# Residual stack of RNN, state-space, LSTM and output layers, chunk by chunk

A Trainium2 kernel in raw Bass, and a series of changes to it. Each change is traced through the code, then its result is given.

The kernel walks 1024 time steps of four sequences in 32 chunks of 32 steps, as a software pipeline: while chunk i runs the RNN, chunk i - 1 is in the state-space layer, chunk i - 2 in the LSTM and chunk i - 3 in the output layer. The tensor engine does the matmuls into eight PSUM banks, the vector engine does transposes, sums, cell updates and the scan, ACT does the activations, gpsimd copies inputs and adds residuals, and SP issues most of the loads and the output stores. The hidden states of the RNN and the LSTM are kept as fp16 high and low parts, and each step goes from matmul through transpose, reduction and tanh back to the state. Semaphores are kept in two sets that alternate by chunk. In each chunk SP waits for four engines on `arrive`, clears the previous chunk's set, and raises `go`, which each of the four awaits before it enters the next chunk.

## The inputs

The reference program's inputs, by name, type and shape:

~~~text
x: float32 [4, 1024, 512]
cond_1024: float32 [4, 512]
L0_cond_Wx: float32 [512, 512]
L0_cond_Wh: float32 [512, 512]
L0_cond_b: float32 [512]
L1_cond_conv_b: float32 [512]
L1_cond_Wp: float32 [512, 128]
L1_cond_bp: float32 [128]
L1_cond_Ws: float32 [512, 64]
L1_cond_bs: float32 [64]
L1_cond_A_log: float32 [64]
L1_cond_dt_log: float32 [64]
L1_cond_Wo: float32 [64, 512]
L1_cond_bo: float32 [512]
L2_cond_Wx: float32 [512, 2048]
L2_cond_Wh: float32 [512, 2048]
L2_cond_b: float32 [2048]
L3_cond_base_layer: float32 [512, 512]
L3_cond_w1: float32 [512, 512]
L3_cond_b1: float32 [512]
L3_cond_w2: float32 [512, 8192]
L3_cond_b2: float32 [8192]
L3_cond_ln_g: float32 [512]
L3_cond_ln_b: float32 [512]
~~~

## The kernel

This version passes the check below. Parts that the changes do not touch are left out, as marked.

~~~python
import numpy as np
import concourse.bass as bass
from concourse import mybir
from contextlib import ExitStack
F32 = mybir.dt.float32
F16 = mybir.dt.float16
U32 = mybir.dt.uint32
ALU = mybir.AluOpType
ACT = mybir.ActivationFunctionType
AX = mybir.AxisListType
RMAX = bass.bass_isa.ReduceOp.max
P = 128
NB, T, D = 4, 1024, 512
CT = 32
NCH = T // CT
TOK = NB * CT
KB = D // P
QC = 32
NQ = P // QC
G = 4
GB = G * KB
NS = 64
TAPS = 4
RANK = 8
LN_EPS = 1e-5
H_SCALE = 4096.0
R_SCALE = 8192.0
NH = 2
HB = KB // NH
HG = G * HB
HW = HG * QC
RW = KB * QC
LO = 16
XS = 2 * LO
PIECES = [(a, a + 4) for a in range(0, CT, 4)]
# ... lines 36 to 38 left out
WQ = W2C // NQ
DP = WQ // RANK
W2BUFS = 3
VROWS = 56
XT_STEP = 4
HALO_STEP = 14
OUT_STEPS = [5, 11, 28, 29]
OUT_FREE_STEP = 8
SSM_MMS = [("u", TAPS - 1, b) for b in range(KB)] + [(c, k, b) for c in "BC" for k in range(TAPS) for b in range(KB)]
SSM_CUTS = [0, 9, 18, 27, 36]
EXP_STEP = 2
SERIES_STEP = 3
CT_STEP = 5
L0_STEPS = [6, 7, 8, 10]
X1_STEP = 6
WO_STEP = 9
X2_STEP = 10
HOLD_STEPS = [30, 31]
HS = CT * NB // 2
HT = HS // 2
LOG1P = (1.9999999998028126, 0.66666679307440023, 0.39998690902876916, 0.28620722106320493, 0.21393250697162652, 0.24413067815745709)
ARRIVE_STEP = 20
L2_STEP = 12
W1_STEP = 1
GELU_STEP = 2
W2_STEPS = [5 + -(-5 * q // 4) for q in range(W2N)]
LMAX_STEP = 5
LMAX_W = 1024
LMAX_N = KB * G * D // LMAX_W
LSCALE_STEP = LMAX_STEP + LMAX_N
LSPLIT_STEP = LSCALE_STEP + 3
H0_STEPS = [LSPLIT_STEP + G * (k + 1) for k in range(KB)]
WPK_STEP = 3
CB_STEP = 9
SSM_PREP_STEP = CT - 1
LAYER_STEP = CT
FIRST_HOLD = 6
def chunk_work(i):
    return dict(rnn=0 <= i < NCH, l0=i >= 0 and i + 1 < NCH, l0_after=i >= 0 and i + 2 < NCH, mid=1 <= i <= NCH,
                lstm=2 <= i <= NCH + 1, out=3 <= i <= NCH + 2)
FIRST_FULL, LAST_FULL = 4, NCH - 3
assert (LAST_FULL + 1 - FIRST_FULL) % 2 == 0
HEAD = list(range(0, FIRST_FULL))
TAIL = list(range(LAST_FULL + 1, NCH + 3))
def resid_stack_kernel(nc, x, cond, l0_Wx, l0_Wh, l0_b, conv_b, Wp, bp, Ws, bs, A_log, dt_log, Wo, bo,
                       l2_Wx, l2_Wh, l2_b, base, w1, b1, w2, b2, ln_g, ln_b, out):
    ctx = ExitStack()
    with ctx:
        def sb(name, shape, dt=F32):
            return ctx.enter_context(nc.sbuf_tensor(name, shape, dt))
        def pb(name):
            return ctx.enter_context(nc.psum_tensor(name, [P, 512], F32))
        def sem(name):
            return ctx.enter_context(nc.semaphore(name))
        stage = sb("stage", [P, 3 * 2048])
        def reuse(at):
            return stage[:, at * KB * TOK:(at + 1) * KB * TOK]
        whl = sb("lstm_Wh_parts", [P, KB, NH, 2, NQ, HW], F16)
# ... lines 97 to 129 left out
        def hidden(v):
            return v.rearrange("p (b t n) -> p b t n", b=KB, t=CT)
        HALO = TAPS - 1
# ... lines 133 to 149 left out
        prod = [sb(f"lstm_ig_fc{h}", [P, 2, HB * NB]) for h in range(NH)]
        o_s = [sb(f"lstm_o_scaled{h}", [P, HB * NB]) for h in range(NH)]
        tc = [sb(f"lstm_tanh_c{h}", [P, HB * NB]) for h in range(NH)]
        zabs, zmax, ez, den, rden, sr, qr, bt, ct, drive, pol_a, pol_b, st_ = [
            stage[:, 3 * 512 + HS * q:3 * 512 + HS * (q + 1)] for q in range(13)]
        wpk = stage[:, 6 * 512:10 * 512].rearrange("p (k b c) -> p k b c", k=TAPS, b=KB)
        wo2 = stage[:, 10 * 512:11 * 512]
        y = stage[:, 11 * 512:11 * 512 + TOK].rearrange("p (t n) -> p t n", n=NB)
        states = st_.rearrange("p (t n) -> p t n", n=2)
        st0 = sb("state0", [P, 2])
        spw = sb("softplus_work", [P, 9, 2])
        whl32 = wxl
        xl_flat = [t[:, :, :, :].rearrange("p t g n -> p (t g n)") for t in xl]
        w1s = xl_flat[1].rearrange("p (k n) -> p k n", k=KB)
        w2s = [layer[:, q, :, :].rearrange("p k d -> p (k d)") for q in range(W2BUFS)]
        whr32 = layer[:, W2BUFS - 1, :, :]
# ... lines 166 to 174 left out
        psL0, psL1, psR, psOut, psX, psS, psA, psB = [pb(n) for n in
            ("ps_lstm0", "ps_lstm1", "ps_rnn", "ps_out", "ps_x", "ps_ssm", "ps_lstm_in_a", "ps_lstm_in_b")]
        psL = (psL0, psL1)
        arg_r = psR[:, RW:RW + KB * NB].rearrange("p (g n) -> p g n", n=NB)
        arg = [psL0[:, HW + h * HG * NB:HW + (h + 1) * HG * NB].rearrange("p (g n) -> p g n", n=NB) for h in range(NH)]
        psI = (psA, psB)
        d_rnnw, d_rnnx, d_x0, d_rows, d_crow, d_lstmw, d_w1, d_wx, d_ssm, d_xab, d_base, d_b2 = [sem(n) for n in
            ("d_rnnw", "d_rnnx", "d_x0", "d_rows", "d_crow", "d_lstmw", "d_w1", "d_wx", "d_ssm", "d_xab", "d_base", "d_b2")]
        d_w2 = [sem(f"d_w2_{q}") for q in range(W2BUFS)]
        q_id, q_vec, q_cleared = [sem(n) for n in ("q_id", "vec_chain", "cleared")]
        (rows_mm, x0_mm, x0_t, xr0_mm, rmax, rmax_all, r_scaled, r_hi, r_split, rnn_h0_mm, ln_var, ln_std, ln_rows, ln_mm, ln_t,
         w1_mm, hm_t, hm_ready, w2_mm, xw_ready, lmax_s, lmax_all, l_scaled, l_src, l_hi, l_split, lstm_h0_mm, ab_exp,
         ssm_consts, layer_mm, layer_ready, wpk_ready, cb_mm, cb_ready, lmax_row, lmax_top) = [sem(n) for n in (
# ... lines 188 to 190 left out
            "layer_mm", "layer_ready", "wpk_ready", "cb_mm", "cb_ready", "lstm_max_row", "lstm_max_top")]
        arrive = sem("engines_arrived")
        x_arrived = sem("x_arrived")
        go = {e: sem(f"go_{e}") for e in ("pe", "act", "vec", "pool")}
        names = [f"{n}{h}" for h in range(NH) for n in ("lstm_mm", "lstm_summed", "lstm_gated", "lstm_cell", "lstm_tanhc",
                                                        "lstm_h_ready", "lstm_in_ready")]
        names += ["rnn_mm", "rnn_x_filled", "rnn_summed", "rnn_tanh", "rnn_h_ready", "vec_done", "pool_done", "act_done",
                  "xT_mm", "xT_ready", "l0_mm", "l0_ready", "b_mm", "c_mm", "exp_ready", "ct_ready", "y_ready", "wo_mm",
                  "x2_ready", "l2_mm", "l2_ready", "out_mm", "out_ready", "out_stored", "x1_ready", "x3_ready", "next_x_arrived"]
        sets = [{n: sem(f"{n}_{e}") for n in names} for e in range(2)]
        set_range = []
        for e in range(2):
            nums = sorted(s.num for s in sets[e].values())
            assert nums == list(range(nums[0], nums[0] + len(nums)))
            set_range.append(range(nums[0], nums[-1] + 1))
        block = ctx.enter_context(nc.Block())
        def rows(w):
            return w.rearrange("(k p) n -> p k n", p=P)
        def pipeline(eng, body):
            for i in HEAD:
                body(i, i % 2, i, chunk_work(i), chunk_work(i - 1))
            with nc.Fori(FIRST_FULL, LAST_FULL, 2, engines=[eng.engine], hint_back_edge=True, head_slot={eng.engine: 0}) as i:
                for h in range(2):
                    body(i + h, (FIRST_FULL + h) % 2, None, chunk_work(FIRST_FULL + h), chunk_work(FIRST_FULL + 1))
            for i in TAIL:
                body(i, i % 2, i, chunk_work(i), chunk_work(i - 1))
        def next_chunk(eng, name):
            eng.wait_ge(go[name], 1)
            eng.sem_clear(go[name])
        @block.sync
        def _(sp):
            x_v = x.rearrange("n (i t) d -> i n t d", t=CT)
            out_v = out.rearrange("n (i t) d -> i n t d", t=CT)
            def load_w2(q):
                g, k = q // KB, q % KB
                sp.dma_start(w2s[q % W2BUFS], w2[P * k:P * (k + 1), W2C * g:W2C * (g + 1)]).then_inc(d_w2[q % W2BUFS], 16)
            sp.dma_start(xrow[:, :], x_v[0]).then_inc(d_x0, 16)
            sp.dma_start(whr32, rows(l0_Wh)).then_inc(d_rnnw, 16)
            sp.dma_start(wxr[:, :, :], rows(l0_Wx)).then_inc(d_rnnx, 16)
            sp.wait_ge(d_rows, 16 * 12)
            sp.dma_start(w1s, rows(w1)).then_inc(d_w1, 16)
            sp.dma_start(wp[:, :, :], rows(Wp)).then_inc(d_ssm, 16)
            sp.dma_start(ws[:, :, :], rows(Ws)).then_inc(d_ssm, 16)
            for h in range(2):
                sp.dma_start(wo2[NS * h:NS * (h + 1), :], Wo[:, :]).then_inc(d_ssm, 16)
            sp.dma_start(whl32[:, :, :], rows(l2_Wh)).then_inc(d_lstmw, 16)
            for q in range(W2BUFS - 1):
                load_w2(q)
            def body(i, par, known, w, p):
                S, S_last = sets[par], sets[1 - par]
                if known == 1:
                    sp.wait_ge(l_split, NH * KB * G)
                    sp.wait_ge(lstm_h0_mm, KB)
                    sp.dma_start(wxl[:, :, :], rows(l2_Wx)).then_inc(d_wx, 16)
                if w["l0_after"]:
                    sp.wait_ge(S["xT_mm"], 1)
                    sp.dma_start(xrow[:, :], x_v[i + 2]).then_inc(S["next_x_arrived"], 16)
                if known == 0:
                    sp.wait_ge(r_split, KB)
                    sp.wait_ge(rnn_h0_mm, 1)
                    for q in range(W2BUFS - 1, W2N):
                        if q >= W2BUFS:
                            sp.wait_ge(w2_mm, q - W2BUFS + 1)
                        load_w2(q)
                    sp.dma_start(baseI, rows(base)).then_inc(d_base, 16)
                    sp.wait_ge(w1_mm, 1)
                    for e, dst in ((0, xab[:, :, :]), (1, xbb)):
                        sp.wait_ge(xw_ready, W2G // 2 * (e + 1))
                        for q in range(NQ):
                            for n in range(NB):
                                sp.dma_start(dst[:, n, :].rearrange("r (a q d) -> r a q d", q=NQ, d=DP)[:, :, q, :],
                                             xw[QC * q + n:QC * q + n + 1, e, :, :, :]).then_inc(d_xab, 16)
                if p["out"]:
                    sp.wait_ge(S_last["out_stored"], 16 * NB)
                sp.wait_ge(arrive, 4)
                sp.sem_clear(set_range[1 - par])
                sp.sem_clear(arrive)
                for e in go.values():
                    sp.sem_inc(e, 1)
                if w["out"]:
                    sp.wait_ge(S["out_ready"], 1)
                    for n in range(NB):
                        sp.dma_start(out_v[i - 3, n], orow[CT * n:CT * (n + 1), :]).then_inc(S["out_stored"], 16)
            pipeline(sp, body)
            sp.wait_ge(sets[TAIL[-1] % 2]["out_stored"], 16 * NB)
        @block.gpsimd
        def _(pool):
            nc.gpsimd.memset(ident[:, :], 0.0).then_inc(q_id, 1)
            pool.wait_ge(q_id, 1)
            nc.gpsimd.affine_select(out=ident[:, :], in_=ident[:, :], compare_op=ALU.not_equal, fill=1.0, base=0,
                                    pattern=[[-1, P]], channel_multiplier=1).then_inc(q_id, 1)
            pool.wait_ge(q_id, 2)
            nc.gpsimd.memset(y, 0.0).then_inc(q_id, 1)
            pool.wait_ge(q_id, 3)
            pool.wait_ge(rmax, 1)
            nc.gpsimd.partition_all_reduce(wmaxa[:, 0:1], wmax[:, 0:1], P, RMAX).then_inc(rmax_all, 1)
            def body(_i, par, known, w, p):
                S, S_last = sets[par], sets[1 - par]
                n = [0]
                def step(ins):
                    n[0] += 1
                    ins.then_inc(S["pool_done"], 1)
                    pool.wait_ge(S["pool_done"], n[0])
                Q = nc.gpsimd
                def fill(s):
                    for h in range(NH):
                        if s >= 2:
                            pool.wait_ge(S[f"lstm_summed{h}"], s - 1)
                        elif p["lstm"]:
                            pool.wait_ge(S_last[f"lstm_summed{h}"], CT - 1 + s)
                        Q.tensor_copy(tr[h][s % 2][:, :, XS:XS + NB],
                                      xl[par][:, s, h * HG:(h + 1) * HG, :]).then_inc(S[f"lstm_in_ready{h}"], 1)
                def fill_rnn(s):
                    if s >= 2:
                        pool.wait_ge(S["rnn_summed"], s - 1)
                    else:
                        if p["rnn"]:
                            pool.wait_ge(S_last["rnn_summed"], CT - 1 + s)
                        if s == 0 and p["l0"]:
                            pool.wait_ge(S_last["l0_ready"], KB)
                        if s == 0 and known == 0:
                            pool.wait_ge(x0_t, 1 + KB)
                    Q.tensor_copy(tr_r[s % 2][:, :, XS:XS + NB], xr[par][:, :, s, :]).then_inc(S["rnn_x_filled"], 1)
                def x1_piece(a, z, par=par, S=S):
                    pool.wait_ge(S["rnn_tanh"], z)
                    Q.tensor_tensor(x1T[par][:, :, HALO + a:HALO + z, :], xT[par][:, :, a:z, :], hr[:, :, a:z, :], ALU.add
                                    ).then_inc(S["x1_ready"], 1)
                def x3_piece(a, z, par=par, S=S):
                    for h in range(NH):
                        pool.wait_ge(S[f"lstm_h_ready{h}"], z)
                    Q.tensor_tensor(x3s[par][:, :, a:z, :], x2s[par][:, :, a:z, :], hl[:, :, a:z, :], ALU.add
                                    ).then_inc(S["x3_ready"], 1)
                if w["lstm"]:
                    pool.wait_ge(S_last["l2_ready"], GB)
                if w["rnn"]:
                    fill_rnn(0)
# ... lines 327 to 355 left out
        def _(act):
# ... lines 357 to 376 left out
            act.dma_start(xrow[:, :], x.rearrange("n (i t) d -> i n t d", t=CT)[1]).then_inc(x_arrived, 16)
            nc.scalar.activation(stat[:, 6:7], stat[:, 2:3], ACT.Tanh).then_inc(ln_std, 1)
            act.wait_ge(r_scaled, 1)
            for k in range(KB):
                nc.scalar.activation(whr[:, k, 0, :, :].rearrange("p j (b c) -> p j b c", b=KB),
                                     whr32[:, k, :].rearrange("p (b j c) -> p j b c", b=KB, c=QC),
                                     ACT.Identity, scale=wscale[:, 0:1]).then_inc(r_hi, 1)
            act.wait_ge(r_scaled, 2)
            for m in range(KB):
                act.wait_ge(xr0_mm, m // 2 + 1)
                nc.scalar.activation(xr[0][:, m, :, :], (psA, psB)[m // 2][:, TOK * m:TOK * (m + 1)].rearrange("p (t n) -> p t n", n=NB),
                                     ACT.Identity, bias=b_rsc[:, m:m + 1], scale=xscale_r[:, :]).then_inc(x0_t, 1)
            gate_scale = act.alloc_register("gate_scale")
            rnn_scale = act.alloc_register("rnn_scale")
            act.reg_load(rnn_scale, unscale[0:1, 0:1].bitcast(U32))
            A = nc.scalar
            def body(_i, par, known, w, p):
                S, S_last = sets[par], sets[1 - par]
                def hidden_layer():
                    act.wait_ge(hm_t, 1)
                    for m in range(KB):
                        A.activation(hmT[:, m, 0:NB], hm_arg[:, m, 0:NB], ACT.Gelu, bias=b1T[:, m:m + 1]).then_inc(hm_ready, 1)
                def low_rank_rows(g):
                    act.wait_ge(w2_mm, KB * (g + 1))
                    A.activation(xw[:, g // (W2G // 2), :, g % (W2G // 2), :],
                                 (psB, psOut)[g % 2][:, 0:WQ].rearrange("p (d r) -> p r d", r=RANK), ACT.Copy).then_inc(xw_ready, 1)
                def lstm_weights(u):
                    k, g = u // G, u % G
                    src = whl32[:, k, g * D:(g + 1) * D]
                    if u == 0:
                        act.wait_ge(l_scaled, 1)
                    A.activation(src, src, ACT.Identity, scale=lgate[:, g // (G - 1):g // (G - 1) + 1]).then_inc(l_src, 1)
                    act.wait_ge(l_src, u + 1)
                    for h in range(NH):
                        A.activation(whl[:, k, h, 0, :, g * HB * QC:(g + 1) * HB * QC].rearrange("p j (b c) -> p j b c", b=HB),
                                     src.rearrange("p (h b j c) -> p h j b c", h=NH, b=HB, j=NQ)[:, h], ACT.Copy).then_inc(l_hi, 1)
                def gates(h, s):
                    act.wait_ge(S[f"lstm_summed{h}"], s + 1)
                    A.activation(gate[h][:, 0:G, :].rearrange("p g q -> p (g q)"), psL0[:, HW + h * HG * NB:HW + (h + 1) * HG * NB],
                                 ACT.Tanh, scale=gate_scale).then_inc(S[f"lstm_gated{h}"], 1)
                def out_gate(h, s):
                    act.wait_ge(S[f"lstm_gated{h}"], s + 1)
                    A.activation(o_s[h][:, :], gate[h][:, 2, :], ACT.Copy, scale=H_SCALE, bias=H_SCALE)
                def tanh_cell(h, s):
                    act.wait_ge(S[f"lstm_cell{h}"], s + 1)
                    A.activation(tc[h][:, :], cell[h], ACT.Tanh, scale=0.5).then_inc(S[f"lstm_tanhc{h}"], 1)
                for s in range(CT):
                    if w["lstm"]:
                        gates(0, s)
                        out_gate(0, s)
                        gates(1, s)
                        tanh_cell(0, s)
                        out_gate(1, s)
                        tanh_cell(1, s)
                    if s == 0 and p["rnn"]:
                        act.wait_ge(S_last["x1_ready"], len(PIECES))
                    if w["rnn"]:
                        act.wait_ge(S["rnn_summed"], s + 1)
                        A.activation(hr[:, :, s, :], arg_r, ACT.Tanh, scale=rnn_scale).then_inc(S["rnn_tanh"], 1)
                    if s == ARRIVE_STEP:
                        act.sem_inc(arrive, 1)
                    if known == 0:
# ... lines 439 to 444 left out
                        if WPK_STEP <= s < WPK_STEP + TAPS * KB // 2:
                            if s == WPK_STEP:
                                act.wait_ge(d_ssm, 16 * 4)
                            for u in range(2 * (s - WPK_STEP), 2 * (s - WPK_STEP + 1)):
                                k, b = u // KB, u % KB
                                A.activation(wpk[:, k, b, :], wp[:, b, :], ACT.Copy, scale=condT[:, b, k:k + 1]).then_inc(wpk_ready, 1)
                        if s == SSM_PREP_STEP - 1:
                            A.activation(spw[:, 0, :], ab, ACT.Abs).then_inc(ab_exp, 1)
                            act.wait_ge(ab_exp, 1)
                            A.activation(spw[:, 1, :], spw[:, 0, :], ACT.Exp, scale=-1.0).then_inc(ab_exp, 1)
                            act.reg_load(gate_scale, unscale[0:1, 1:2].bitcast(U32))
                    if w["l0"]:
# ... lines 457 to 505 left out
        def _(vec):
            n = [0]
            def prep(ins, wait=True):
                n[0] += 1
                ins.then_inc(q_vec, 1)
                if wait:
                    vec.wait_ge(q_vec, n[0])
            V = nc.vector
            CLEAR = [hrs[:, :, :], hls[:, :, :], cell[0], cell[1], st0[:, :], x1T[0][:, :, :, :], psL0[:, :], psL1[:, :], psR[:, :],
# ... lines 515 to 528 left out
            def scales(e, hs):
                prep(V.tensor_scalar(wpow[:, e:e + 1], wmaxa[:, e:e + 1], 1e-18, None, ALU.max))
                prep(V.tensor_scalar(wpow[:, e:e + 1].bitcast(U32), wpow[:, e:e + 1].bitcast(U32), 0x7F800000, None, ALU.bitwise_and))
                prep(V.tensor_scalar(wscale[:, e:e + 1].bitcast(U32), wpow[:, e:e + 1].bitcast(U32), 0x7F800000, None, ALU.bitwise_xor))
                prep(V.tensor_scalar(wscale[:, e:e + 1], wscale[:, e:e + 1], 4096.0, None, ALU.mult), wait=False)
                prep(V.tensor_scalar(unscale[:, e:e + 1], wpow[:, e:e + 1], 0.5 / 4096.0 / hs, None, ALU.mult))
# ... lines 535 to 559 left out
            def prepare(r):
# ... lines 561 to 600 left out
                if SSM_PREP_STEP <= r < SSM_PREP_STEP + 4:
                    a_exp, a_max, a_den, a_s, a_q, a_0, a_1 = [spw[:, q, :] for q in range(1, 8)]
                    if r == SSM_PREP_STEP:
                        vec.wait_ge(ab_exp, 2)
                        prep(V.tensor_scalar(a_max, ab, 0.0, None, ALU.max), wait=False)
                        prep(V.tensor_scalar(a_den, a_exp, 2.0, None, ALU.add))
                        prep(V.reciprocal(a_den, a_den))
# ... lines 608 to 617 left out
                    if r == SSM_PREP_STEP + 3:
# ... lines 619 to 621 left out
                        prep(V.memset(decay[:, :], 1.0))
                        V.tensor_scalar(decay[:, :], decay[:, :], decay1[:, :], None, ALU.mult).then_inc(ssm_consts, 1)
                if r == LAYER_STEP:
                    vec.wait_ge(d_base, 16)
                    vec.wait_ge(q_id, 2)
                    for b in range(KB):
                        d = baseI[:, b, P * b:P * (b + 1)]
                        prep(V.scalar_tensor_tensor(out=d, in0=ident[:, :], scalar=2.0, in1=d, op0=ALU.mult, op1=ALU.add), wait=(b == KB - 1))
                if r > LAYER_STEP and (r - LAYER_STEP) % 2 == 1:
                    u = (r - LAYER_STEP) // 2
# ... lines 632 to 634 left out
            def body(_i, par, known, w, p):
                S, S_last = sets[par], sets[1 - par]
                n = [0]
                def mark(ins):
                    n[0] += 1
                    ins.then_inc(S["vec_done"], 1)
                    return n[0]
                def half(t, h):
                    return t[:, h * HB:(h + 1) * HB]
                def transpose(h, s):
                    if known == 2 and s == 0:
                        vec.wait_ge(lstm_h0_mm, KB)
                    if s == 0:
                        vec.wait_ge(S[f"lstm_in_ready{h}"], 1)
                    vec.wait_ge(S[f"lstm_mm{h}"], s + 1)
                    return mark(V.transpose(tr[h][s % 2][:, :, 0:QC], psL[h][:, 0:HW].rearrange("p (g c) -> p g c", c=QC)))
                def reduce(h, s, at):
                    vec.wait_ge(S["vec_done"], at)
                    three = tr[h][s % 2][:, :, :].rearrange("p g (s n) -> p g s n", n=NB)[:, :, 0:XS // NB + 1:LO // NB, :]
                    V.tensor_reduce(arg[h], three.rearrange("p g s n -> p g n s"), AX.X, ALU.add
                                    ).then_inc(S[f"lstm_summed{h}"], 1)
                def products(h, s):
                    vec.wait_ge(S[f"lstm_gated{h}"], s + 1)
                    return mark(V.scalar_tensor_tensor(out=prod[h][:, :, :], in0=gate[h][:, 0:2, :], scalar=1.0,
                                                       in1=gate[h][:, G - 1:G + 1, :], op0=ALU.add, op1=ALU.mult))
                def new_cell(h, at):
                    vec.wait_ge(S["vec_done"], at)
                    V.scalar_tensor_tensor(out=cell[h], in0=prod[h][:, 1, :], scalar=0.5, in1=prod[h][:, 0, :],
                                           op0=ALU.mult, op1=ALU.add).then_inc(S[f"lstm_cell{h}"], 1)
                def next_x_filled(h, s):
                    if s + 1 < CT:
                        vec.wait_ge(S[f"lstm_in_ready{h}"], s + 2)
                def tanh_done(h, s):
                    vec.wait_ge(S[f"lstm_tanhc{h}"], s + 1)
                o3 = [t[:, :].rearrange("p (b n) -> p b n", b=HB) for t in o_s]
                t3 = [t[:, :].rearrange("p (b n) -> p b n", b=HB) for t in tc]
                def h_part(h, s):
                    return mark(V.tensor_tensor(half(hl, h)[:, :, s, :], o3[h], t3[h], ALU.mult))
                def hi_part(h):
                    return mark(V.tensor_tensor(half(hls, h)[:, :, 0:NB], o3[h], t3[h], ALU.mult))
                def lo_part(h, s, at):
                    vec.wait_ge(S["vec_done"], at)
                    V.tensor_tensor(half(hls, h)[:, :, LO:LO + NB], half(hl, h)[:, :, s, :], half(hls, h)[:, :, 0:NB], ALU.subtract
                                    ).then_inc(S[f"lstm_h_ready{h}"], 1)
                def ssm_stage(s, part):
                    if s == SERIES_STEP and part == 0:
                        vec.wait_ge(S["exp_ready"], 1)
                        m_den[0] = mark(V.tensor_scalar(den, ez, 2.0, None, ALU.add))
                    if s == SERIES_STEP and part == 2:
                        vec.wait_ge(S["vec_done"], m_den[0])
                        mark(V.reciprocal(rden[:, 0:HT], den[:, 0:HT]))
                    if s == SERIES_STEP + 1 and part == 0:
                        m_den[0] = mark(V.reciprocal(rden[:, HT:HS], den[:, HT:HS]))
                    if s == SERIES_STEP + 1 and part == 2:
                        vec.wait_ge(S["vec_done"], m_den[0])
                        at = mark(V.tensor_tensor(sr, ez, rden, ALU.mult))
                        vec.wait_ge(S["vec_done"], at)
                        m_q[0] = mark(V.tensor_tensor(qr, sr, sr, ALU.mult))
                    if s == SERIES_STEP + 2 and part == 0:
                        vec.wait_ge(S["vec_done"], m_q[0])
                        m_p[0] = mark(V.tensor_scalar(pol_a, qr, LOG1P[5], None, ALU.mult))
                    if s == SERIES_STEP + 2 and part == 2:
                        series(pol_b, pol_a, LOG1P[4], qr)
                        series(pol_a, pol_b, LOG1P[3], qr)
                    if s == SERIES_STEP + 3 and part == 0:
                        series(pol_b, pol_a, LOG1P[2], qr)
                    if s == SERIES_STEP + 3 and part == 2:
                        series(pol_a, pol_b, LOG1P[1], qr)
                        series(pol_b, pol_a, LOG1P[0], sr)
                    if s == SERIES_STEP + 4 and part == 0:
                        vec.wait_ge(S["exp_ready"], 2)
                        vec.wait_ge(S["vec_done"], m_p[0])
                        m_p[0] = mark(V.tensor_tensor(bt, pol_b, zmax, ALU.add))
                    if s == SERIES_STEP + 4 and part == 2:
                        vec.wait_ge(S["vec_done"], m_p[0])
                        at = mark(V.scalar_tensor_tensor(out=drive, in0=psS[:, HS:2 * HS], scalar=b_u, in1=bt, op0=ALU.add, op1=ALU.mult))
                        vec.wait_ge(S["vec_done"], at)
                        scan(0)
                    if s == SERIES_STEP + 5 and part == 0:
                        m_p[0] = scan(1)
                    if s == SERIES_STEP + 5 and part == 2:
                        vec.wait_ge(S["vec_done"], m_p[0])
                        vec.wait_ge(S["ct_ready"], 1)
                        mark(V.tensor_copy(st0[:, :], states[:, CT - 1, :]))
                        if known == 1:
                            vec.wait_ge(q_id, 3)
                        for h in range(2):
                            own = slice(NS * h, NS * (h + 1))
                            V.scalar_tensor_tensor(out=y[own, :, 2 * h:2 * h + 2], in0=states[own], scalar=spt[own, 1:2],
                                                   in1=ct.rearrange("p (t n) -> p t n", n=2)[own], op0=ALU.mult, op1=ALU.mult
                                                   ).then_inc(S["y_ready"], 1)
                def series(out_, in_, c, x_):
                    vec.wait_ge(S["vec_done"], m_p[0])
                    m_p[0] = mark(V.scalar_tensor_tensor(out=out_, in0=in_, scalar=c, in1=x_, op0=ALU.add, op1=ALU.mult))
                def scan(j):
                    dv = drive.rearrange("p (t n) -> p t n", n=2)
                    return mark(V.tensor_tensor_scan(states[:, :, j], decay[:, :], dv[:, :, j], st0[:, j:j + 1], ALU.mult, ALU.add))
                m_den, m_q, m_p = [0], [0], [0]
                def transpose_rnn(s):
                    if known == 0 and s == 0:
                        vec.wait_ge(rnn_h0_mm, 1)
                    vec.wait_ge(S["rnn_x_filled"], s + 1)
                    vec.wait_ge(S["rnn_mm"], s + 1)
                    return mark(V.transpose(tr_r[s % 2][:, :, 0:QC], psR[:, 0:RW].rearrange("p (g c) -> p g c", c=QC)))
                def reduce_rnn(s, at):
                    vec.wait_ge(S["vec_done"], at)
                    three = tr_r[s % 2][:, :, :].rearrange("p g (s n) -> p g s n", n=NB)[:, :, 0:XS // NB + 1:LO // NB, :]
                    V.tensor_reduce(arg_r, three.rearrange("p g s n -> p g n s"), AX.X, ALU.add).then_inc(S["rnn_summed"], 1)
                for s in range(CT):
                    if s == ARRIVE_STEP:
                        vec.sem_inc(arrive, 1)
                    if w["mid"] and not w["lstm"]:
                        ssm_stage(s, 0)
                    if w["lstm"]:
                        at = transpose(0, s)
                        reduce(0, s, at)
                        at = transpose(1, s)
                        p_at = products(0, s)
                        reduce(1, s, at)
                        new_cell(0, p_at)
                        if w["rnn"]:
                            r_at = transpose_rnn(s)
# ... lines 757 to 766 left out
                        hi_part(1)
                        next_x_filled(1, s)
                        at = h_part(1, s)
                        if w["rnn"]:
                            reduce_rnn(s, r_at)
                        lo_part(1, s, at)
                    elif w["rnn"]:
                        r_at = transpose_rnn(s)
                        reduce_rnn(s, r_at)
                    if w["mid"]:
                        ssm_stage(s, 2)
                    if w["rnn"]:
                        vec.wait_ge(S["rnn_tanh"], s + 1)
                        at = mark(V.tensor_scalar(hrs[:, :, 0:NB], hr[:, :, s, :], R_SCALE, None, ALU.mult))
                        vec.wait_ge(S["vec_done"], at)
                        V.scalar_tensor_tensor(out=hrs[:, :, LO:LO + NB], in0=hr[:, :, s, :], scalar=R_SCALE, in1=hrs[:, :, 0:NB],
                                               op0=ALU.mult, op1=ALU.subtract).then_inc(S["rnn_h_ready"], 1)
                    if known in (0, 1):
                        prepare(CT * known + s)
                next_chunk(vec, "vec")
            pipeline(vec, body)
        @block.tensor
        def _(pe):
            mm = nc.tensor.matmul
            def hold(n, bank=psS):
                for _ in range(n):
                    mm(bank[:, 3 * TOK:4 * TOK], ident[:, :], ident[:, :], start=True, stop=True)
            pe.wait_ge(q_id, 2)
            hold(FIRST_HOLD, psOut)
            pe.wait_ge(d_x0, 16)
# ... lines 797 to 799 left out
            pe.wait_ge(d_rows, 16 * 12)
            mm(psS[:, 0:VROWS], vrow[:, :], ident[0:VROWS, 0:VROWS], start=True, stop=True).then_inc(rows_mm, 1)
            for h in range(2):
                mm(psS[NS * h:NS * (h + 1), VROWS:VROWS + 5], nrow[:, :], ident[0:5, 0:5], start=True, stop=True,
                   tile_position=(0, NS * h)).then_inc(rows_mm, 1)
            hold(FIRST_HOLD, psOut)
            pe.wait_ge(x0_t, 1)
# ... lines 807 to 816 left out
            def light(r):
                s = r % CT
                if r < CT:
                    return (r > 0 and s not in (XT_STEP, CB_STEP) and r not in W2_STEPS and r not in H0_STEPS
                            and s not in L0_STEPS)
                return s == X2_STEP + 1
# ... lines 823 to 885 left out
            def body(_i, par, known, w, p):
                S, S_last = sets[par], sets[1 - par]
                for s in range(CT):
# ... lines 889 to 894 left out
                        def products(h, k, parts=(0, 1)):
                            for e in parts:
                                for j in range(NQ):
                                    ins = mm(psL[h][QC * j:QC * j + LO + NB, 0:HW], hls[:, k, :], whl[:, k, h, e, j, :],
                                             start=(k == 0 and e == 0), stop=(k == KB - 1 and e == 1), tile_position=(0, QC * j))
                            return ins
# ... lines 901 to 961 left out
                    if w["mid"] and s < len(SSM_CUTS) - 1:
                        if s == 0:
                            pe.wait_ge(S_last["x1_ready"], len(PIECES))
                            if known == 1:
                                pe.wait_ge(wpk_ready, TAPS * KB)
                            if p["mid"]:
                                pe.wait_ge(S_last["l2_ready"], GB)
                        for q in range(SSM_CUTS[s], SSM_CUTS[s + 1]):
                            c, k, b = SSM_MMS[q]
                            w_ = dict(u=ws[:, b, :], B=wpk[:, k, b, 0:NS], C=wpk[:, k, b, NS:2 * NS])[c]
                            first, end = (b == 0, b == KB - 1) if c == "u" else (k == 0 and b == 0, k == TAPS - 1 and b == KB - 1)
                            for h in range(2):
                                o_ = dict(u=psS[NS * h:NS * (h + 1), HS:2 * HS], B=psS[NS * h:NS * (h + 1), 0:HS],
                                          C=psB[NS * h:NS * (h + 1), 0:HS])[c]
# ... lines 976 to 997 left out
                           start=(b == 0), stop=False)
                    if s in HOLD_STEPS and known != 1:
                        hold(3)
                    elif known in (0, 1) and light(CT * known + s):
                        hold(3)
                    if w["mid"] and s == WO_STEP:
                        pe.wait_ge(S["y_ready"], 2)
                        for b in range(KB):
                            last = mm(psX[:, TOK * b:TOK * (b + 1)], wo2[:, P * b:P * (b + 1)], y.rearrange("p t n -> p (t n)"),
                                      start=False, stop=(b == KB - 1))
                        last.then_inc(S["wo_mm"], 1)
                    if w["mid"] and L2_STEP <= s < L2_STEP + GB:
                        u = s - L2_STEP
                        g, b = u // KB, u % KB
                        if u == 0:
                            if known == 1:
# ... lines 1014 to 1025 left out
            pipeline(pe, body)
def x_transpose(mm, xrow, psX, ident, b):
    w_ = xrow[:, P * b:P * (b + 1)]
    return mm(psX[:, TOK * b:TOK * (b + 1)], w_, ident[:, :], start=True, stop=True)
def rnn_in(mm, wxr, xT, psI, m, k):
    w_ = wxr[:, k, P * m:P * (m + 1)]
    return mm(psI[:, TOK * m:TOK * (m + 1)], w_, xT[:, k, :, :].rearrange("p t n -> p (t n)"),
              start=(k == 0), stop=(k == KB - 1))
N_CLEAR = 13
_INS = ['x', 'cond_1024', 'L0_cond_Wx', 'L0_cond_Wh', 'L0_cond_b', 'L1_cond_conv_b', 'L1_cond_Wp', 'L1_cond_bp',
# ... lines 1036 to 1038 left out
def kernel(**inputs):
# ... lines 1040 to 1043 left out
    for name in _INS:
        a = np.ascontiguousarray(inputs[name])
        arrays[f"in_{name}"] = a
        args.append(nc.dram_tensor(f"in_{name}", a.shape, mybir.dt.from_np(a.dtype), kind="ExternalInput").ap())
    out = nc.dram_tensor("out_0", (NB, T, D), F32, kind="ExternalOutput").ap()
# ... lines 1049 to 1052 left out
~~~

## The check

Each version is built for the chip and then run in the instruction-level simulator with its race detector on. The run must end, and the outputs must be finite and agree with the reference within bounds. A version can fail by a data race (a PSUM bank conflict among them), a semaphore race, a deadlock, NaN or inf, wrong values, a read of memory that it has not written, or a refusal by the build. The simulator fills memory that was never written with NaN and refuses most reads of bytes that still belong to an earlier tile.

## Change 1, to the kernel above

~~~diff
--- before.py
+++ after.py
@@ -207,12 +207,7 @@
         def rows(w):
             return w.rearrange("(k p) n -> p k n", p=P)
         def pipeline(eng, body):
-            for i in HEAD:
-                body(i, i % 2, i, chunk_work(i), chunk_work(i - 1))
-            with nc.Fori(FIRST_FULL, LAST_FULL, 2, engines=[eng.engine], hint_back_edge=True, head_slot={eng.engine: 0}) as i:
-                for h in range(2):
-                    body(i + h, (FIRST_FULL + h) % 2, None, chunk_work(FIRST_FULL + h), chunk_work(FIRST_FULL + 1))
-            for i in TAIL:
+            for i in range(NCH + 3):
                 body(i, i % 2, i, chunk_work(i), chunk_work(i - 1))
         def next_chunk(eng, name):
             eng.wait_ge(go[name], 1)
~~~

The change replaces the HEAD loop, the `nc.Fori` loop and the TAIL loop in `pipeline` with one Python loop that unrolls every chunk on each engine. Two things are to be checked: whether `body` emits the same work for the middle chunks when `known` is a chunk number instead of None, and whether the `arrive`/`go` handshake alone orders each `sem_clear(set_range[1 - par])` against all uses of that set.

For chunks 4 to 29 every key of `chunk_work(i)` is True: `l0_after` needs i + 2 < 32, which 29 meets. `chunk_work(i - 1)` covers 3 to 28 and is all True too, so `w` and `p` equal what `chunk_work(FIRST_FULL + h)` and `chunk_work(FIRST_FULL + 1)` gave. The printed tests of `known` name only 0, 1 and 2. Parity agrees because FIRST_FULL = 4 is even, and `x_v[i + 2]` reaches index 31 of 32. The middle chunks emit the same work.

The loop was built with `engines=[eng.engine]`, one loop per engine, so its back edge joined no two engines. SP passes `sp.wait_ge(arrive, 4)`, clears the older set and `arrive`, and only then raises each `go`; `next_chunk` holds an engine for its `go`, so a set is used again only after its clear. Old uses come first: ACT's `S_last["x1_ready"]` wait stands at s == 0, ahead of ARRIVE_STEP = 20, and SP itself waits for `S_last["out_stored"]`. The unrolled stream repeats these waits, so each clear keeps its order.

Verdict: it passes the check.

Result: the version passed the check.

## Change 2, to the kernel above

~~~diff
--- before.py
+++ after.py
@@ -178,6 +178,7 @@
         arg_r = psR[:, RW:RW + KB * NB].rearrange("p (g n) -> p g n", n=NB)
         arg = [psL0[:, HW + h * HG * NB:HW + (h + 1) * HG * NB].rearrange("p (g n) -> p g n", n=NB) for h in range(NH)]
         psI = (psA, psB)
+        cell_p = [psL1[:, HW:HW + HB * NB], psR[:, RW + KB * NB:RW + KB * NB + HB * NB]]
         d_rnnw, d_rnnx, d_x0, d_rows, d_crow, d_lstmw, d_w1, d_wx, d_ssm, d_xab, d_base, d_b2 = [sem(n) for n in
             ("d_rnnw", "d_rnnx", "d_x0", "d_rows", "d_crow", "d_lstmw", "d_w1", "d_wx", "d_ssm", "d_xab", "d_base", "d_b2")]
         d_w2 = [sem(f"d_w2_{q}") for q in range(W2BUFS)]
@@ -419,7 +420,7 @@
                     A.activation(o_s[h][:, :], gate[h][:, 2, :], ACT.Copy, scale=H_SCALE, bias=H_SCALE)
                 def tanh_cell(h, s):
                     act.wait_ge(S[f"lstm_cell{h}"], s + 1)
-                    A.activation(tc[h][:, :], cell[h], ACT.Tanh, scale=0.5).then_inc(S[f"lstm_tanhc{h}"], 1)
+                    A.activation(tc[h][:, :], cell_p[h], ACT.Tanh, scale=0.5).then_inc(S[f"lstm_tanhc{h}"], 1)
                 for s in range(CT):
                     if w["lstm"]:
                         gates(0, s)
@@ -659,8 +660,11 @@
                                                        in1=gate[h][:, G - 1:G + 1, :], op0=ALU.add, op1=ALU.mult))
                 def new_cell(h, at):
                     vec.wait_ge(S["vec_done"], at)
-                    V.scalar_tensor_tensor(out=cell[h], in0=prod[h][:, 1, :], scalar=0.5, in1=prod[h][:, 0, :],
+                    V.scalar_tensor_tensor(out=cell_p[h], in0=prod[h][:, 1, :], scalar=0.5, in1=prod[h][:, 0, :],
                                            op0=ALU.mult, op1=ALU.add).then_inc(S[f"lstm_cell{h}"], 1)
+                def keep_cell(h):
+                    mark(V.scalar_tensor_tensor(out=cell[h], in0=prod[h][:, 1, :], scalar=0.5, in1=prod[h][:, 0, :],
+                                                op0=ALU.mult, op1=ALU.add))
                 def next_x_filled(h, s):
                     if s + 1 < CT:
                         vec.wait_ge(S[f"lstm_in_ready{h}"], s + 2)
@@ -770,6 +774,8 @@
                         if w["rnn"]:
                             reduce_rnn(s, r_at)
                         lo_part(1, s, at)
+                        keep_cell(0)
+                        keep_cell(1)
                     elif w["rnn"]:
                         r_at = transpose_rnn(s)
                         reduce_rnn(s, r_at)
~~~

The change has `new_cell` write the cell state to PSUM in `cell_p` for `tanh_cell`, and adds `keep_cell` to recompute it into `cell` at the step's end. Two things are to be checked: whether accesses to `cell_p` are ordered against all others to `psL1` and `psR`, and whether each `keep_cell` write and its `vec_done` increment land before `products` reads `cell` and the set is cleared.

`cell_p` takes columns 256:264 of `psL1`, beside the matmuls' 0:HW, and 144:152 of `psR`, past `arg_r`. `transpose(1, s)` waits for `lstm_mm1` ahead of `new_cell(0, p_at)`, `transpose_rnn(s)` waits for `rnn_mm` ahead of half 1's, and the next matmuls read `hls` or `hrs`, written after the vector engine has used `tc`, the result of the `cell_p` reads. These accesses stay ordered.

Between steps, `reduce` waits for a `vec_done` count above both `keep_cell` marks, so `products` reads the finished `cell`. In chunk 33 `rnn` and `mid` are False, so nothing waits on `vec_done` after step 31's two marks; `next_chunk` needs only `go`. In chunk 34 only `out` is True, and the vector engine goes straight to `vec.sem_inc(arrive, 1)`. The Trainium skill (PSUM — Partial Sum Buffer) states that a sequencer instruction waits for earlier ones to be dispatched, not completed. SP can therefore pass `sp.wait_ge(arrive, 4)` and clear set 1 while the last two `vec_done` increments are outstanding. No later chunk uses set 1, so a chip's outputs would not change, but the clear is unordered.

Verdict: it fails with a semaphore race.

Result: the version failed with a semaphore race.

~~~text
SemaphoreRace: SP (I-314) clears semaphore 220:vec_done_1 from 320 to 0 but is not ordered after these increments of it, which may then land after it:
  DVE (I-17158) (incremented it to 319)
  DVE (I-17159) (incremented it to 320)
~~~

## Change 3, to the kernel above

~~~diff
--- before.py
+++ after.py
@@ -644,8 +644,6 @@
                 def transpose(h, s):
                     if known == 2 and s == 0:
                         vec.wait_ge(lstm_h0_mm, KB)
-                    if s == 0:
-                        vec.wait_ge(S[f"lstm_in_ready{h}"], 1)
                     vec.wait_ge(S[f"lstm_mm{h}"], s + 1)
                     return mark(V.transpose(tr[h][s % 2][:, :, 0:QC], psL[h][:, 0:HW].rearrange("p (g c) -> p g c", c=QC)))
                 def reduce(h, s, at):
~~~

The change removes the wait on `lstm_in_ready` that the vector engine made in `transpose` at step 0 of each chunk. Two things are to be checked: whether another wait orders the read of `tr[h][0]` in `reduce(h, 0)` after the copy made by `fill(0)`, and whether `next_x_filled` still covers the filled columns for every later step.

`reduce(0, s, at)` at step 0 reads `three`, whose column groups of `tr[0][0]` are 0:4, 16:20 and 32:36. `transpose` writes 0:QC, which is 0:32, so group 32:36 (XS = 32) comes only from the gpsimd copy in `fill(0)`, which raises `lstm_in_ready0` to 1. In chunk 2, the first with `lstm`, the vector engine waits ahead of that read for `lstm_h0_mm`, for `lstm_mm0` at 1 and for `vec_done` at 1. The first two come from the tensor engine, which does not read `tr`; the third is the vector engine's own transpose. None of them follows the copy, so the read can overtake it and sum columns that do not yet hold the layer input.

`next_x_filled(h, s)` waits for s + 2, so step s covers the copy for step s + 1, values 2 to 32, and later steps stay covered. It stands behind `reduce` inside its step, so its first wait comes too late for step 0. The unordered read there is a data race.

Verdict: it fails with a data race.

Result: the version failed with a data race.

~~~text
RaceCondition: Single-core race (core 0)
READ(lstm_sums_00) without proper synchronization with prior op WRITE(lstm_sums_00) which is Pool instruction #94, but this READ is only synchronized with Pool instructions through #91.
Prior Instruction I-511 :  PL TensorCopy out=[dt.float32@lstm_sums_00_set+32:[[288, 128], [36, 8], [1, 4]]] in=[dt.float32@lstm_in_0_set:[[2048, 128], [1, 32]]]  update:S[lstm_in_ready0_0]++1
Current Instruction I-7485 : DVE TensorReduce wait:S[vec_done_0]>=1 out=[dt.float32@ps_lstm0_set+256:[[512, 128], [1, 32]]] in=[dt.float32@lstm_sums_00_set:[[288, 128], [36, 8], [1, 4], [16, 3]]] op=AluOpType.add axis=AxisListType.X  update:S[lstm_summed0_0]++1
~~~

## Change 4, to the kernel above

This one passes the check and is taken as given; some later changes start from it.

~~~diff
--- before.py
+++ after.py
@@ -194,7 +194,7 @@
         go = {e: sem(f"go_{e}") for e in ("pe", "act", "vec", "pool")}
         names = [f"{n}{h}" for h in range(NH) for n in ("lstm_mm", "lstm_summed", "lstm_gated", "lstm_cell", "lstm_tanhc",
                                                         "lstm_h_ready", "lstm_in_ready")]
-        names += ["rnn_mm", "rnn_x_filled", "rnn_summed", "rnn_tanh", "rnn_h_ready", "vec_done", "pool_done", "act_done",
+        names += ["rnn_mm", "rnn_x_filled", "rnn_summed", "rnn_tanh", "rnn_h_hi", "rnn_h_ready", "vec_done", "pool_done", "act_done",
                   "xT_mm", "xT_ready", "l0_mm", "l0_ready", "b_mm", "c_mm", "exp_ready", "ct_ready", "y_ready", "wo_mm",
                   "x2_ready", "l2_mm", "l2_ready", "out_mm", "out_ready", "out_stored", "x1_ready", "x3_ready", "next_x_arrived"]
         sets = [{n: sem(f"{n}_{e}") for n in names} for e in range(2)]
@@ -644,8 +644,6 @@
                 def transpose(h, s):
                     if known == 2 and s == 0:
                         vec.wait_ge(lstm_h0_mm, KB)
-                    if s == 0:
-                        vec.wait_ge(S[f"lstm_in_ready{h}"], 1)
                     vec.wait_ge(S[f"lstm_mm{h}"], s + 1)
                     return mark(V.transpose(tr[h][s % 2][:, :, 0:QC], psL[h][:, 0:HW].rearrange("p (g c) -> p g c", c=QC)))
                 def reduce(h, s, at):
@@ -740,6 +738,19 @@
                     vec.wait_ge(S["vec_done"], at)
                     three = tr_r[s % 2][:, :, :].rearrange("p g (s n) -> p g s n", n=NB)[:, :, 0:XS // NB + 1:LO // NB, :]
                     V.tensor_reduce(arg_r, three.rearrange("p g s n -> p g n s"), AX.X, ALU.add).then_inc(S["rnn_summed"], 1)
+                def rnn_hi(S_, s):
+                    vec.wait_ge(S_["rnn_tanh"], s + 1)
+                    V.tensor_scalar(hrs[:, :, 0:NB], hr[:, :, s, :], R_SCALE, None, ALU.mult).then_inc(S_["rnn_h_hi"], 1)
+                def rnn_lo(S_, s):
+                    vec.wait_ge(S_["rnn_h_hi"], s + 1)
+                    V.scalar_tensor_tensor(out=hrs[:, :, LO:LO + NB], in0=hr[:, :, s, :], scalar=R_SCALE, in1=hrs[:, :, 0:NB],
+                                           op0=ALU.mult, op1=ALU.subtract).then_inc(S_["rnn_h_ready"], 1)
+                carried = w["rnn"] and p["lstm"]
+                if w["lstm"]:
+                    for h in range(NH):
+                        vec.wait_ge(S[f"lstm_in_ready{h}"], 1)
+                if carried:
+                    rnn_hi(S_last, CT - 1)
                 for s in range(CT):
                     if s == ARRIVE_STEP:
                         vec.sem_inc(arrive, 1)
@@ -747,6 +758,8 @@
                         ssm_stage(s, 0)
                     if w["lstm"]:
                         at = transpose(0, s)
+                        if s == 0 and carried:
+                            rnn_lo(S_last, CT - 1)
                         reduce(0, s, at)
                         at = transpose(1, s)
                         p_at = products(0, s)
@@ -775,12 +788,9 @@
                         reduce_rnn(s, r_at)
                     if w["mid"]:
                         ssm_stage(s, 2)
-                    if w["rnn"]:
-                        vec.wait_ge(S["rnn_tanh"], s + 1)
-                        at = mark(V.tensor_scalar(hrs[:, :, 0:NB], hr[:, :, s, :], R_SCALE, None, ALU.mult))
-                        vec.wait_ge(S["vec_done"], at)
-                        V.scalar_tensor_tensor(out=hrs[:, :, LO:LO + NB], in0=hr[:, :, s, :], scalar=R_SCALE, in1=hrs[:, :, 0:NB],
-                                               op0=ALU.mult, op1=ALU.subtract).then_inc(S["rnn_h_ready"], 1)
+                    if w["rnn"] and (s + 1 < CT or not w["lstm"]):
+                        rnn_hi(S, s)
+                        rnn_lo(S, s)
                     if known in (0, 1):
                         prepare(CT * known + s)
                 next_chunk(vec, "vec")
~~~

## Change 5, on top of change 4

~~~diff
--- before.py
+++ after.py
@@ -53,7 +53,7 @@
 X1_STEP = 6
 WO_STEP = 9
 X2_STEP = 10
-HOLD_STEPS = [30, 31]
+HOLD_STEPS = [31]
 HS = CT * NB // 2
 HT = HS // 2
 LOG1P = (1.9999999998028126, 0.66666679307440023, 0.39998690902876916, 0.28620722106320493, 0.21393250697162652, 0.24413067815745709)
@@ -153,9 +153,9 @@
         zabs, zmax, ez, den, rden, sr, qr, bt, ct, drive, pol_a, pol_b, st_ = [
             stage[:, 3 * 512 + HS * q:3 * 512 + HS * (q + 1)] for q in range(13)]
         wpk = stage[:, 6 * 512:10 * 512].rearrange("p (k b c) -> p k b c", k=TAPS, b=KB)
-        wo2 = stage[:, 10 * 512:11 * 512]
-        y = stage[:, 11 * 512:11 * 512 + TOK].rearrange("p (t n) -> p t n", n=NB)
+        y = stage[:, 11 * 512:11 * 512 + HS]
         states = st_.rearrange("p (t n) -> p t n", n=2)
+        wo_pad = sb("ssm_Wo_by_half", [P, 2, D])
         st0 = sb("state0", [P, 2])
         spw = sb("softplus_work", [P, 9, 2])
         whl32 = wxl
@@ -231,8 +231,9 @@
             sp.dma_start(w1s, rows(w1)).then_inc(d_w1, 16)
             sp.dma_start(wp[:, :, :], rows(Wp)).then_inc(d_ssm, 16)
             sp.dma_start(ws[:, :, :], rows(Ws)).then_inc(d_ssm, 16)
+            sp.wait_ge(q_id, 3)
             for h in range(2):
-                sp.dma_start(wo2[NS * h:NS * (h + 1), :], Wo[:, :]).then_inc(d_ssm, 16)
+                sp.dma_start(wo_pad[NS * h:NS * (h + 1), h, :], Wo[:, :]).then_inc(d_ssm, 16)
             sp.dma_start(whl32[:, :, :], rows(l2_Wh)).then_inc(d_lstmw, 16)
             for q in range(W2BUFS - 1):
                 load_w2(q)
@@ -280,7 +281,7 @@
             nc.gpsimd.affine_select(out=ident[:, :], in_=ident[:, :], compare_op=ALU.not_equal, fill=1.0, base=0,
                                     pattern=[[-1, P]], channel_multiplier=1).then_inc(q_id, 1)
             pool.wait_ge(q_id, 2)
-            nc.gpsimd.memset(y, 0.0).then_inc(q_id, 1)
+            nc.gpsimd.memset(wo_pad[:, :, :], 0.0).then_inc(q_id, 1)
             pool.wait_ge(q_id, 3)
             pool.wait_ge(rmax, 1)
             nc.gpsimd.partition_all_reduce(wmaxa[:, 0:1], wmax[:, 0:1], P, RMAX).then_inc(rmax_all, 1)
@@ -714,13 +715,8 @@
                         vec.wait_ge(S["vec_done"], m_p[0])
                         vec.wait_ge(S["ct_ready"], 1)
                         mark(V.tensor_copy(st0[:, :], states[:, CT - 1, :]))
-                        if known == 1:
-                            vec.wait_ge(q_id, 3)
-                        for h in range(2):
-                            own = slice(NS * h, NS * (h + 1))
-                            V.scalar_tensor_tensor(out=y[own, :, 2 * h:2 * h + 2], in0=states[own], scalar=spt[own, 1:2],
-                                                   in1=ct.rearrange("p (t n) -> p t n", n=2)[own], op0=ALU.mult, op1=ALU.mult
-                                                   ).then_inc(S["y_ready"], 1)
+                        V.scalar_tensor_tensor(out=y, in0=st_, scalar=spt[:, 1:2], in1=ct, op0=ALU.mult, op1=ALU.mult
+                                               ).then_inc(S["y_ready"], 1)
                 def series(out_, in_, c, x_):
                     vec.wait_ge(S["vec_done"], m_p[0])
                     m_p[0] = mark(V.scalar_tensor_tensor(out=out_, in0=in_, scalar=c, in1=x_, op0=ALU.add, op1=ALU.mult))
@@ -1011,10 +1007,12 @@
                     elif known in (0, 1) and light(CT * known + s):
                         hold(3)
                     if w["mid"] and s == WO_STEP:
-                        pe.wait_ge(S["y_ready"], 2)
+                        pe.wait_ge(S["y_ready"], 1)
                         for b in range(KB):
-                            last = mm(psX[:, TOK * b:TOK * (b + 1)], wo2[:, P * b:P * (b + 1)], y.rearrange("p t n -> p (t n)"),
-                                      start=False, stop=(b == KB - 1))
+                            o_ = psX[:, TOK * b:TOK * (b + 1)].rearrange("p (t n) -> p t n", n=NB)
+                            for h in range(2):
+                                last = mm(o_[:, :, 2 * h:2 * h + 2], wo_pad[:, h, P * b:P * (b + 1)],
+                                          y.rearrange("p (t n) -> p t n", n=2), start=False, stop=(b == KB - 1 and h == 1))
                         last.then_inc(S["wo_mm"], 1)
                     if w["mid"] and L2_STEP <= s < L2_STEP + GB:
                         u = s - L2_STEP
~~~

The change stores `y` compactly and computes the output projection with a zero-padded `wo_pad`, one strided matmul per half, and drops one hold step. Two things are to be checked: whether the `start=False` matmuls into strided columns of `psX` add exactly each half's contribution, and whether the `wo_pad` memset, the `Wo` loads and the single `y_ready` increment are ordered before those matmuls.

`y` now holds 32 steps by 2 columns in every partition, 64 partitions per half. `wo_pad[:, h, :]` carries Wo in half h's 64 partitions and zeros in the other 64, so a contraction over all 128 leaves only half h's product, written to columns 2h:2h + 2 of each group of NB = 4. Each `psX` column still takes exactly one `Wo` matmul, with `start=False`, as in the version it starts from, so whether it adds is unchanged. The halves write disjoint columns and both use all 128 array rows, one row tile.

gpsimd's memset raises `q_id` to 3, SP waits for 3 and then issues both `Wo` loads. `d_ssm` collects 4 × 16 = 64; ACT waits for `16 * 4` before its `wpk` copies, and the tensor engine waits for `wpk_ready` at 16 in chunk 1, s == 0, ahead of WO_STEP = 9. One instruction writes all 64 columns of `y` and adds the single `y_ready` that is awaited. The dropped hold multiplied `ident` into `psS` 384:512, which no printed line reads, and the hold at step 31 remains. Both places hold.

Verdict: it passes the check.

Result: the version passed the check.

## Change 6, on top of change 4

~~~diff
--- before.py
+++ after.py
@@ -207,12 +207,7 @@
         def rows(w):
             return w.rearrange("(k p) n -> p k n", p=P)
         def pipeline(eng, body):
-            for i in HEAD:
-                body(i, i % 2, i, chunk_work(i), chunk_work(i - 1))
-            with nc.Fori(FIRST_FULL, LAST_FULL, 2, engines=[eng.engine], hint_back_edge=True, head_slot={eng.engine: 0}) as i:
-                for h in range(2):
-                    body(i + h, (FIRST_FULL + h) % 2, None, chunk_work(FIRST_FULL + h), chunk_work(FIRST_FULL + 1))
-            for i in TAIL:
+            for i in range(NCH + 3):
                 body(i, i % 2, i, chunk_work(i), chunk_work(i - 1))
         def next_chunk(eng, name):
             eng.wait_ge(go[name], 1)
@@ -788,9 +783,12 @@
                         reduce_rnn(s, r_at)
                     if w["mid"]:
                         ssm_stage(s, 2)
-                    if w["rnn"] and (s + 1 < CT or not w["lstm"]):
-                        rnn_hi(S, s)
-                        rnn_lo(S, s)
+                    if w["rnn"]:
+                        vec.wait_ge(S["rnn_tanh"], s + 1)
+                        at = mark(V.tensor_scalar(hrs[:, :, 0:NB], hr[:, :, s, :], R_SCALE, None, ALU.mult))
+                        vec.wait_ge(S["vec_done"], at)
+                        V.scalar_tensor_tensor(out=hrs[:, :, LO:LO + NB], in0=hr[:, :, s, :], scalar=R_SCALE, in1=hrs[:, :, 0:NB],
+                                               op0=ALU.mult, op1=ALU.subtract).then_inc(S["rnn_h_ready"], 1)
                     if known in (0, 1):
                         prepare(CT * known + s)
                 next_chunk(vec, "vec")
~~~

The change unrolls `pipeline` into one Python loop and restores the in-step `hrs` update for every step, with the carried `rnn_hi` and `rnn_lo` calls left in place. Two things are to be checked: whether `body` emits the same middle-chunk work with `known` numeric, and whether `rnn_h_hi` and `rnn_h_ready` in `S_last` take the counts that the carried calls and their consumers expect.

For chunks 4 to 29 all keys of `chunk_work(i)` and `chunk_work(i - 1)` are True, FIRST_FULL is even so parity agrees, and the printed tests of `known` name 0, 1 and 2 only. The unrolled middle chunks emit the loop's work.

`carried` is first True in chunk 3, since chunk 2 is the first with `lstm`. Chunk 2's step 31 now ends with the restored pair: `hrs[:, :, 0:NB]` is written, a `vec_done` wait follows, and the subtract reads it as `in1` and raises `rnn_h_ready` to 32. Chunk 3 is entered through `go` and waits for `lstm_in_ready0`, `lstm_in_ready1` and, in `rnn_hi(S_last, CT - 1)`, for `rnn_tanh` at 32. None of these follows the subtract, so the carried write of `hrs[:, :, 0:NB]` is unordered against that read.

A second fault lies behind it. The restored update never raises `rnn_h_hi`, so the carried call leaves it at 1 while `rnn_lo(S_last, CT - 1)` waits for 32 and would never pass. `rnn_hi` is issued first, so the race is met first.

Verdict: it fails with a data race.

Result: the version failed with a data race.

~~~text
RaceCondition: Single-core race (core 0)
WRITE(rnn_h_parts) without proper synchronization with prior op READ(rnn_h_parts) which is DVE instruction #1015, but this WRITE is only synchronized with DVE instructions through #1014.
Prior Instruction I-27394 : DVE TensorScalarPtr wait:S[vec_done_0]>=336 out=[dt.float16@rnn_h_parts_set+16:[[80, 128], [20, 4], [1, 4]]] in=[dt.float32@rnn_h_set+124:[[512, 128], [128, 4], [1, 4]], 8192, dt.float16@rnn_h_parts_set:[[80, 128], [20, 4], [1, 4]]] op0=AluOpType.mult reverse0=False op1=AluOpType.subtract reverse1=False apply_transpose=False is_tensor_scalar_addr=False is_scalar_tensor_tensor=True is_tensor_tensor_scan=False negate_second_output=False  update:S[rnn_h_ready_0]++1
[cut]
~~~

## Change 7, to the kernel above

~~~diff
--- before.py
+++ after.py
@@ -178,6 +178,7 @@
         arg_r = psR[:, RW:RW + KB * NB].rearrange("p (g n) -> p g n", n=NB)
         arg = [psL0[:, HW + h * HG * NB:HW + (h + 1) * HG * NB].rearrange("p (g n) -> p g n", n=NB) for h in range(NH)]
         psI = (psA, psB)
+        cell_p = [psL1[:, HW:HW + HB * NB], psR[:, RW + KB * NB:RW + KB * NB + HB * NB]]
         d_rnnw, d_rnnx, d_x0, d_rows, d_crow, d_lstmw, d_w1, d_wx, d_ssm, d_xab, d_base, d_b2 = [sem(n) for n in
             ("d_rnnw", "d_rnnx", "d_x0", "d_rows", "d_crow", "d_lstmw", "d_w1", "d_wx", "d_ssm", "d_xab", "d_base", "d_b2")]
         d_w2 = [sem(f"d_w2_{q}") for q in range(W2BUFS)]
@@ -419,7 +420,7 @@
                     A.activation(o_s[h][:, :], gate[h][:, 2, :], ACT.Copy, scale=H_SCALE, bias=H_SCALE)
                 def tanh_cell(h, s):
                     act.wait_ge(S[f"lstm_cell{h}"], s + 1)
-                    A.activation(tc[h][:, :], cell[h], ACT.Tanh, scale=0.5).then_inc(S[f"lstm_tanhc{h}"], 1)
+                    A.activation(tc[h][:, :], cell_p[h], ACT.Tanh, scale=0.5).then_inc(S[f"lstm_tanhc{h}"], 1)
                 for s in range(CT):
                     if w["lstm"]:
                         gates(0, s)
@@ -659,8 +660,11 @@
                                                        in1=gate[h][:, G - 1:G + 1, :], op0=ALU.add, op1=ALU.mult))
                 def new_cell(h, at):
                     vec.wait_ge(S["vec_done"], at)
-                    V.scalar_tensor_tensor(out=cell[h], in0=prod[h][:, 1, :], scalar=0.5, in1=prod[h][:, 0, :],
+                    V.scalar_tensor_tensor(out=cell_p[h], in0=prod[h][:, 1, :], scalar=0.5, in1=prod[h][:, 0, :],
                                            op0=ALU.mult, op1=ALU.add).then_inc(S[f"lstm_cell{h}"], 1)
+                def keep_cell(h):
+                    return mark(V.scalar_tensor_tensor(out=cell[h], in0=prod[h][:, 1, :], scalar=0.5, in1=prod[h][:, 0, :],
+                                                       op0=ALU.mult, op1=ALU.add))
                 def next_x_filled(h, s):
                     if s + 1 < CT:
                         vec.wait_ge(S[f"lstm_in_ready{h}"], s + 2)
@@ -770,6 +774,8 @@
                         if w["rnn"]:
                             reduce_rnn(s, r_at)
                         lo_part(1, s, at)
+                        keep_cell(0)
+                        kept_at = keep_cell(1)
                     elif w["rnn"]:
                         r_at = transpose_rnn(s)
                         reduce_rnn(s, r_at)
@@ -783,6 +789,8 @@
                                                op0=ALU.mult, op1=ALU.subtract).then_inc(S["rnn_h_ready"], 1)
                     if known in (0, 1):
                         prepare(CT * known + s)
+                if w["lstm"]:
+                    vec.wait_ge(S["vec_done"], kept_at)
                 next_chunk(vec, "vec")
             pipeline(vec, body)
         @block.tensor
~~~

The change has `new_cell` write to PSUM in `cell_p`, adds `keep_cell` to recompute `cell` in place, and waits for the last `keep_cell` before `next_chunk`. Two things are to be checked: whether the wait on `kept_at` covers every outstanding `keep_cell` write and `vec_done` increment, and whether the `cell_p` columns of `psL1` and `psR` are free and their accesses ordered against the other engines.

`kept_at` is the count returned by `keep_cell(1)` in step 31, the later of the two marks. Where `rnn` is True the `hrs` mark behind it is awaited as well; in chunks 32 and 33 `rnn` is False and `kept_at` is the chunk's last count. The new wait thus covers every `vec_done` increment ahead of `next_chunk` and of the next `vec.sem_inc(arrive, 1)`, so SP clears after them. Between steps, `reduce` waits for a higher count, so both `keep_cell` writes land before `products` reads `cell`.

HW is 256, so `cell_p[0]` is 256:264 of `psL1`, outside the matmuls' 0:HW; `arg_r` ends at 144 of `psR`, where `cell_p[1]` starts. `transpose(1, s)` waits for `lstm_mm1` before `new_cell(0, p_at)`, and `transpose_rnn(s)` waits for `rnn_mm` before half 1's. ACT reads behind `lstm_cell`. The next matmuls read `hls` and `hrs`, written only after the vector engine has used `tc`, the result of those ACT reads. The same use of `tc` stands ahead of `reduce_rnn`, the vector engine's next write to `psR`. Both banks are re-entered in order.

Verdict: it passes the check.

Result: the version passed the check.
